# Sharing the softmax normalisation of the attention rows between VectorE and GpSimd

A Trainium2 kernel in raw Bass, reviewed for correctness before it was run.

## The reference

~~~python
import numpy as np
import jax
import jax.numpy as jnp
def _softmax(x, axis=-1):
    return jax.nn.softmax(x, axis=axis)
def _gelu(x):
    return jax.nn.gelu(x, approximate=True)
def _silu(x):
    return jax.nn.silu(x)
def _sigmoid(x):
    return jax.nn.sigmoid(x)
def _layernorm(x, axis=-1, eps=1e-05):
    m = jnp.mean(x, axis=axis, keepdims=True)
    v = jnp.var(x, axis=axis, keepdims=True)
    return (x - m) / jnp.sqrt(v + eps)
def _scatter_add(tgt, idx, src, axis=0):
    return tgt.at[idx].add(src)
def _segment_sum(src, seg, n):
    return jax.ops.segment_sum(src, seg, n)
kernel_name = 'mk_conv_seq_d1_conv_nchw256_r4_248427'
def setup_inputs(seed: int=0):
    np.random.seed(seed)
    _w = jnp.asarray
    def _rec_inputs():
        import jax
        import jax.numpy as jnp
        _gk = jax.random.key(seed)
        x = 7.22e-05 + 1 * jax.random.normal(jax.random.fold_in(_gk, 1), (8, 64, 16, 16), jnp.float32)
        return x
    x = _rec_inputs()
    def _L0_conv_setup():
        import jax, jax.numpy as jnp
        import numpy as np
        EPS = 1e-05
        GROUPS = 32
        def group_norm(x, w, b):
            B, C, H, W = x.shape
            g = GROUPS
            xr = x.reshape(B, g, C // g, H * W)
            mean = xr.mean(axis=(2, 3), keepdims=True)
            var = xr.var(axis=(2, 3), keepdims=True)
            h = ((xr - mean) / jnp.sqrt(var + EPS)).reshape(B, C, H, W)
            return h * w[None, :, None, None] + b[None, :, None, None]
        key = jax.random.key(seed)
        ks = jax.random.split(key, 7)
        B, C, H, W = (8, 64, 16, 16)
        d = C // 8
        x = jax.random.normal(ks[0], (B, C, H, W), dtype=jnp.float32)
        norm_w = 1.0 + 0.1 * jax.random.normal(ks[1], (C,), dtype=jnp.float32)
        norm_b = 0.1 * jax.random.normal(ks[2], (C,), dtype=jnp.float32)
        s = 1.0 / np.sqrt(C)
        Wq = jax.random.normal(ks[3], (d, C), dtype=jnp.float32) * s
        Wk = jax.random.normal(ks[4], (d, C), dtype=jnp.float32) * s
        Wv = jax.random.normal(ks[5], (C, C), dtype=jnp.float32) * s
        Wproj = jax.random.normal(ks[6], (C, C), dtype=jnp.float32) * s
        gamma = jnp.full((1,), 0.5, dtype=jnp.float32)
        return {'x': x, 'norm_w': norm_w, 'norm_b': norm_b, 'Wq': Wq, 'Wk': Wk, 'Wv': Wv, 'Wproj': Wproj, 'gamma': gamma}
    _L0_conv_all = _L0_conv_setup()
    _L0_conv_in = {k: v for k, v in _L0_conv_all.items() if k in ('norm_w', 'norm_b', 'Wq', 'Wk', 'Wv', 'Wproj', 'gamma')}
    del _L0_conv_all
    return {'x': x, 'L0_conv_norm_w': _L0_conv_in['norm_w'], 'L0_conv_norm_b': _L0_conv_in['norm_b'], 'L0_conv_Wq': _L0_conv_in['Wq'], 'L0_conv_Wk': _L0_conv_in['Wk'], 'L0_conv_Wv': _L0_conv_in['Wv'], 'L0_conv_Wproj': _L0_conv_in['Wproj'], 'L0_conv_gamma': _L0_conv_in['gamma']}
def reference(x, L0_conv_norm_w, L0_conv_norm_b, L0_conv_Wq, L0_conv_Wk, L0_conv_Wv, L0_conv_Wproj, L0_conv_gamma):
    import jax
    import jax.numpy as jnp
    def _L0_conv_ref(x, norm_w, norm_b, Wq, Wk, Wv, Wproj, gamma):
        import jax, jax.numpy as jnp
        import numpy as np
        EPS = 1e-05
        GROUPS = 32
        def group_norm(x, w, b):
            B, C, H, W = x.shape
            g = GROUPS
            xr = x.reshape(B, g, C // g, H * W)
            mean = xr.mean(axis=(2, 3), keepdims=True)
            var = xr.var(axis=(2, 3), keepdims=True)
            h = ((xr - mean) / jnp.sqrt(var + EPS)).reshape(B, C, H, W)
            return h * w[None, :, None, None] + b[None, :, None, None]
        B, C, H, W = x.shape
        N = H * W
        h = group_norm(x, norm_w, norm_b)
        hf = h.reshape(B, C, N)
        d = Wq.shape[0]
        q = jnp.einsum('dc,bcn->bnd', Wq, hf)
        k = jnp.einsum('dc,bcn->bdn', Wk, hf)
        v = jnp.einsum('oc,bcn->bno', Wv, hf)
        scale = d ** (-0.5)
        attn = jax.nn.softmax(jnp.einsum('bnd,bdm->bnm', q, k) * scale, axis=-1)
        out = jnp.einsum('bnm,bmo->bno', attn, v)
        out = out.transpose(0, 2, 1).reshape(B, C, H, W)
        proj = jnp.einsum('oc,bchw->bohw', Wproj, out)
        return x + gamma[0] * proj
    def _gn(v, G=32, eps=1e-05):
        B_, C_, H_, W_ = v.shape
        g = v.reshape(B_, G, C_ // G, H_, W_)
        m = jnp.mean(g, axis=(2, 3, 4), keepdims=True)
        s = jnp.var(g, axis=(2, 3, 4), keepdims=True)
        return ((g - m) / jnp.sqrt(s + eps)).reshape(v.shape)
    def _ln_c(v, eps=1e-06):
        m = jnp.mean(v, axis=1, keepdims=True)
        s = jnp.var(v, axis=1, keepdims=True)
        return (v - m) / jnp.sqrt(s + eps)
    def _ln_t(v, eps=1e-05):
        m = jnp.mean(v, axis=-1, keepdims=True)
        s = jnp.var(v, axis=-1, keepdims=True)
        return (v - m) / jnp.sqrt(s + eps)
    def _to_tokens(v):
        B_, C_, H_, W_ = v.shape
        return v.reshape(B_, C_, H_ * W_).transpose(0, 2, 1)
    def _from_tokens(t, like):
        B_, C_, H_, W_ = like.shape
        return t.transpose(0, 2, 1).reshape(B_, C_, H_, W_)
    x = _L0_conv_ref(x, L0_conv_norm_w, L0_conv_norm_b, L0_conv_Wq, L0_conv_Wk, L0_conv_Wv, L0_conv_Wproj, L0_conv_gamma)
    return x
_drawn_inputs = setup_inputs
def setup_inputs(seed=0):
    import zlib
    import numpy as np
    out = dict(_drawn_inputs(seed))
    spreads = {}
    factors = {'L0_conv_norm_w': 2.878}
    for name, (base, spread) in spreads.items():
        noise = np.random.default_rng([zlib.crc32(name.encode()), seed]).standard_normal(out[name].shape)
        drawn = base * np.exp(spread * noise) if base else spread * noise
        out[name] = jnp.asarray(drawn.astype(out[name].dtype))
    for name, factor in factors.items():
        out[name] = (out[name] * factor).astype(out[name].dtype)
    return out
~~~

## The kernel before

This version passed the check below.

~~~python
from contextlib import ExitStack
import concourse.bass as bass
from concourse import mybir
ALU = mybir.AluOpType
ACT = mybir.ActivationFunctionType
AX_X = mybir.AxisListType.X
F32 = mybir.dt.float32
F32R = mybir.dt.float32r
BF16 = mybir.dt.bfloat16
B, C, HH, WW = 8, 64, 16, 16
N = HH * WW
GROUPS = 32
CPG = C // GROUPS
D = C // 8
EPS = 1e-5
SCALE = float(D) ** -0.5
P = 128
PAIRS = B // 2
QUADS = B // 4
PARTS = 4
ROWS = PARTS * D
NH = N // P
NORM_W, NORM_B, GAMMA, QMASK, KMASK = range(5)
WQ = KMASK + 1
WK = WQ + 2 * ROWS
WV = WK + 2 * ROWS
WPROJ = WV + P
PACK_COLS = WPROJ + P
NORMED_BY_POOL = ()
COPIED_BY_DVE = (1,4)
WARM = (3968, 768, 896, 384)
def build_attention(nc, x, pack, out):
    x_pairs = x.rearrange("(j s) c n -> j (s c) n", s=2)
    out_pairs = out.rearrange("(j s) c n -> j (s c) n", s=2)
    with ExitStack() as ctx:
        def sb(name, shape, dt=F32):
            return ctx.enter_context(nc.sbuf_tensor(name, shape, dt))
        def bank(name):
            return ctx.enter_context(nc.psum_tensor(name, [P, 512], F32))
        def sem(name):
            return ctx.enter_context(nc.semaphore(name))
        X = sb("X", [P, PAIRS, N])
        par = sb("par", [P, PACK_COLS])
        zeros = sb("zeros", [P, 512], BF16)
        neg_half_g = sb("neg_half_g", [P, P])
        ident = sb("ident", [P, P])
        exponent = sb("exponent", [P, 2])
        warm_exp = sb("warm_exp", [P, 1])
        stats = sb("stats", [P, PAIRS, 6])
        mv = sb("mv", [P, PAIRS, 2])
        dev = sb("dev", [P, PAIRS])
        dev2 = sb("dev2", [P, PAIRS])
        var = sb("var", [P, PAIRS])
        neg_mean = sb("neg_mean", [P, PAIRS])
        rstd = sb("rstd", [P, PAIRS])
        mul = sb("mul", [P, PAIRS])
        XC = sb("XC", [P, PAIRS, N])
        H = sb("H", [P, PAIRS, N])
        WU = sb("WU", [P, P])
        QKhi = sb("QKhi", [P, QUADS, 2 * N], F32R)
        Qs = sb("Qs", [P, QUADS, N], F32R)
        Ks = sb("Ks", [P, QUADS, N], F32R)
        WQS = sb("WQS", [P, 2 * ROWS])
        U = sb("U", [P, PAIRS, NH, P])
        negmax = sb("negmax", [P, B, NH])
        den = sb("den", [P, B, NH])
        rec = sb("rec", [P, B, NH])
        E = sb("E", [P, B, NH, N])
        A = sb("A", [P, B, NH, N])
        AT = sb("AT", [P, B, NH, N])
        Y = sb("Y", [P, PAIRS, N])
        bank_t = [bank("t0"), bank("t1")]
        bank_q, bank_k = bank_t
        bank_s = [bank(f"s{i}") for i in range(4)]
        bank_u = bank("bank_u")
        bank_o = bank("bank_o")
        bank_gn = [bank_s[3], bank_s[2]]
        bank_m = bank_o
        last = PAIRS - 1
        outputs = [(p, slice(0, N), (bank_o, bank_u)[p % 2]) for p in range(last)]
        outputs += [(last, slice(0, P), bank_u), (last, slice(P, N), bank_o)]
        x_in = [sem(f"x_in{j}") for j in range(PAIRS)]
        par_in = sem("par_in")
        zeros_set, neg_g_set, ident_set = sem("zeros_set"), sem("neg_g_set"), sem("ident_set")
        exponent_set, wq_scaled, pool_chain = sem("exponent_set"), sem("wq_scaled"), sem("pool_chain")
        stats_done, mv_done, group_stats = sem("stats_done"), sem("mv_done"), sem("group_stats")
        dev_done, dev2_done, var_done, neg_mean_done = sem("dev_done"), sem("dev2_done"), sem("var_done"), sem("neg_mean_done")
        rstd_done, mul_done = sem("rstd_done"), sem("mul_done")
        center_even, center_odd = sem("center_even"), sem("center_odd")
        h_even, h_act = sem("h_even"), sem("h_act")
        wu_ready, wu_kept = sem("wu_ready"), sem("wu_kept")
        qk_ready, qk_high, qk_stacked = sem("qk_ready"), sem("qk_high"), sem("qk_stacked")
        u_ready, u_kept = sem("u_ready"), sem("u_kept")
        s_ready, max_done, exp_done = sem("s_ready"), sem("max_done"), sem("exp_done")
        rec_done, normed = sem("rec_done"), [sem("normed0"), sem("normed1")]
        turned, at_even, at_odd = sem("turned"), sem("at_even"), sem("at_odd")
        pv_ready = sem("pv_ready")
        y_done, y_out = sem("y_done"), sem("y_out")
        block = ctx.enter_context(nc.Block())
        @block.sync
        def _(sp):
            for j in (0, 2):
                sp.dma_start(X[:, j, :], x_pairs[j]).then_inc(x_in[j], 16)
            for j in range(last):
                sp.wait_ge(y_done, j + 1)
                sp.dma_start(out_pairs[j], Y[:, j, :]).then_inc(y_out, 16)
            for h in range(NH):
                tokens = slice(h * P, (h + 1) * P)
                sp.wait_ge(y_done, PAIRS + h)
                sp.dma_start(out_pairs[last][:, tokens], Y[:, last, tokens]).then_inc(y_out, 16)
            sp.wait_ge(y_out, 16 * (last + NH))
        @block.gpsimd
        def _(pool):
            nc.gpsimd.memset(ident[:], 0.0).then_inc(pool_chain, 1)
            nc.gpsimd.memset(neg_half_g[:], -1.0 / CPG).then_inc(pool_chain, 1)
            pool.wait_ge(pool_chain, 1)
            nc.gpsimd.affine_select(out=ident[:], in_=ident[:], compare_op=ALU.not_equal, fill=1.0, base=0,
                                    pattern=[[-1, P]], channel_multiplier=1).then_inc(ident_set, 1)
            blocks = neg_half_g[:].rearrange("p (g c) -> p g c", c=CPG)
            pool.wait_ge(pool_chain, 2)
            nc.gpsimd.affine_select(out=blocks, in_=blocks, compare_op=ALU.is_ge, fill=0.0, base=0,
                                    pattern=[[-CPG, P // CPG], [0, CPG]], channel_multiplier=1).then_inc(pool_chain, 1)
            pool.wait_ge(pool_chain, 3)
            nc.gpsimd.affine_select(out=blocks, in_=blocks, compare_op=ALU.is_ge, fill=0.0, base=CPG - 1,
                                    pattern=[[CPG, P // CPG], [0, CPG]], channel_multiplier=-1).then_inc(neg_g_set, 1)
            nc.gpsimd.memset(exponent[:], -0.5).then_inc(exponent_set, 1)
            pool.wait_ge(exponent_set, 1)
            for q in range(QUADS):
                two = slice(2 * q, 2 * q + 2)
                pool.wait_ge(var_done, q + 1)
                nc.gpsimd.tensor_tensor(rstd[:, two], var[:, two], exponent[:], ALU.pow).then_inc(rstd_done, 1)
                if q == 0:
                    pool.wait_ge(par_in, 16)
                    nc.gpsimd.tensor_scalar(WQS[:], par[:, WQ:WQ + 2 * ROWS], SCALE, None,
                                            ALU.mult).then_inc(wq_scaled, 1)
            pool.wait_ge(mul_done, 2)
            pool.wait_ge(center_even, 2)
            nc.gpsimd.tensor_scalar(H[:, 2, :], XC[:, 2, :], mul[:, 2:3], par[:, NORM_B:NORM_B + 1], ALU.mult,
                                    ALU.add).then_inc(h_even, 1)
            for b, h in NORMED_BY_POOL:
                pool.wait_ge(rec_done, b + 1)
                nc.gpsimd.tensor_scalar(A[:, b, h, :], E[:, b, h, :], rec[:, b, h:h + 1], None,
                                        ALU.mult).then_inc(normed[h], 1)
        @block.scalar
        def _(act):
            for j in (1, 3):
                act.dma_start(X[:, j, :], x_pairs[j]).then_inc(x_in[j], 16)
            act.dma_start(par[:], pack).then_inc(par_in, 16)
            act.wait_ge(zeros_set, 1)
            nc.scalar.activation(warm_exp[:], zeros[:, 0:1], ACT.Exp)
            def keep_high(q, t):
                act.wait_ge(qk_ready, 2 * q + t + 1)
                nc.scalar.copy(QKhi[:, q, t * N:(t + 1) * N], (bank_q, bank_k)[t][:, 0:N]).then_inc(qk_high, 1)
            def norm_odd(q):
                j = 2 * q + 1
                act.wait_ge(mul_done, q + 1)
                act.wait_ge(center_odd, q + 1)
                act.wait_ge(par_in, 16)
                nc.scalar.activation(H[:, j, :], XC[:, j, :], ACT.Identity, bias=par[:, NORM_B:NORM_B + 1],
                                     scale=mul[:, j:j + 1]).then_inc(h_act, 1)
            def center(q):
                j = 2 * q + 1
                act.wait_ge(x_in[j], 16)
                act.wait_ge(neg_mean_done, q + 1)
                nc.scalar.activation(XC[:, j, :], X[:, j, :], ACT.Identity,
                                     bias=neg_mean[:, j:j + 1]).then_inc(center_odd, 1)
            def keep_u(q):
                act.wait_ge(u_ready, q + 1)
                nc.scalar.copy(U[:, 2 * q:2 * q + 2, :, :].rearrange("p j h c -> p (j h c)"), bank_u[:]).then_inc(u_kept, 1)
            def exps(b):
                act.wait_ge(max_done, b + 1)
                for h in range(NH):
                    nc.scalar.activation(E[:, b, h, :], bank_s[b % 4][:, h * N:(h + 1) * N], ACT.Exp,
                                         bias=negmax[:, b, h:h + 1], accum_out=den[:, b, h:h + 1]).then_inc(exp_done, 1)
            def keep_turned(b):
                act.wait_ge(turned, b + 1)
                nc.scalar.copy(AT[:, b, :, :].rearrange("p m n -> p (m n)"),
                               bank_t[b % 2][:]).then_inc((at_even, at_odd)[b % 2], 1)
            def keep_wu():
                act.wait_ge(wu_ready, 1)
                nc.scalar.activation(WU[:], bank_m[:, 0:P], ACT.Copy,
                                     scale=par[:, GAMMA:GAMMA + 1]).then_inc(wu_kept, 1)
            center(0)
            keep_wu()
            norm_odd(0)
            center(1)
            keep_high(0, 0)
            keep_high(0, 1)
            norm_odd(1)
            keep_u(0)
            exps(0)
            exps(1)
            keep_u(1)
            for b in range(2, B):
                exps(b)
                if b - 2 not in COPIED_BY_DVE:
                    keep_turned(b - 2)
            keep_turned(B - 2)
        @block.vector
        def _(dve):
            nc.vector.memset(zeros[:], 0.0).then_inc(zeros_set, 1)
            def channel_stats(j):
                dve.wait_ge(x_in[j], 16)
                nc.vector.bn_stats(stats[:, j, :], X[:, j, :]).then_inc(stats_done, 1)
            def channel_mean_var(j):
                dve.wait_ge(stats_done, j + 1)
                nc.vector.bn_aggr(mv[:, j, :], stats[:, j, :]).then_inc(mv_done, 1)
            def of_quad(q):
                return slice(2 * q, 2 * q + 2), bank_gn[q][:, 0:4].rearrange("p (j t) -> p t j", t=2)
            def group_deviation(q):
                two, neg = of_quad(q)
                dve.wait_ge(group_stats, q + 1)
                nc.vector.tensor_tensor(dev[:, two], neg[:, 0, :], mv[:, two, 0], ALU.add).then_inc(dev_done, 1)
                nc.vector.tensor_copy(neg_mean[:, two], neg[:, 0, :]).then_inc(neg_mean_done, 1)
                dve.wait_ge(dev_done, q + 1)
                nc.vector.tensor_tensor(dev2[:, two], dev[:, two], dev[:, two], ALU.mult).then_inc(dev2_done, 1)
            def group_var(q):
                two, neg = of_quad(q)
                dve.wait_ge(dev2_done, q + 1)
                nc.vector.scalar_tensor_tensor(out=var[:, two], in0=dev2[:, two], scalar=EPS, in1=neg[:, 1, :],
                                               op0=ALU.add, op1=ALU.subtract).then_inc(var_done, 1)
            def center(q):
                j = 2 * q
                dve.wait_ge(neg_mean_done, q + 1)
                nc.vector.tensor_scalar(XC[:, j, :], X[:, j, :], neg_mean[:, j:j + 1], None,
                                        ALU.add).then_inc(center_even, 1)
            def factor(q):
                two = slice(2 * q, 2 * q + 2)
                if q == 0:
                    dve.wait_ge(par_in, 16)
                dve.wait_ge(rstd_done, q + 1)
                nc.vector.tensor_scalar(mul[:, two], rstd[:, two], par[:, NORM_W:NORM_W + 1], None,
                                        ALU.mult).then_inc(mul_done, 1)
            def norm_first():
                dve.wait_ge(center_even, 1)
                dve.wait_ge(mul_done, 1)
                nc.vector.tensor_scalar(H[:, 0, :], XC[:, 0, :], mul[:, 0:1], par[:, NORM_B:NORM_B + 1], ALU.mult,
                                        ALU.add).then_inc(h_even, 1)
            def keep_high(q, t):
                dve.wait_ge(qk_ready, 2 * q + t + 1)
                nc.vector.tensor_copy(QKhi[:, q, t * N:(t + 1) * N], (bank_q, bank_k)[t][:, 0:N]).then_inc(qk_high, 1)
            def stack(q, t):
                dst, src, mask = ((Qs, bank_q, QMASK), (Ks, bank_k, KMASK))[t]
                dve.wait_ge(qk_high, 2 * q + t + 1)
                nc.vector.scalar_tensor_tensor(out=dst[:, q, :], in0=QKhi[:, q, t * N:(t + 1) * N].bitcast(F32),
                                               scalar=par[:, mask:mask + 1], in1=src[:, 0:N],
                                               op0=ALU.mult, op1=ALU.add).then_inc(qk_stacked, 1)
            def row_max(b):
                dve.wait_ge(s_ready, b + 1)
                nc.vector.tensor_reduce(negmax[:, b, :], bank_s[b % 4][:].rearrange("p (h m) -> p h m", h=NH),
                                        AX_X, ALU.max, negate=True).then_inc(max_done, 1)
            def reciprocal(b):
                dve.wait_ge(exp_done, NH * (b + 1))
                nc.vector.reciprocal(rec[:, b, :], den[:, b, :]).then_inc(rec_done, 1)
            def normalize(b):
                dve.wait_ge(rec_done, b + 1)
                for h in range(NH):
                    if (b, h) not in NORMED_BY_POOL:
                        nc.vector.tensor_scalar(A[:, b, h, :], E[:, b, h, :], rec[:, b, h:h + 1], None,
                                                ALU.mult).then_inc(normed[h], 1)
            def keep_turned(b):
                dve.wait_ge(turned, b + 1)
                nc.vector.tensor_copy(AT[:, b, :, :].rearrange("p m n -> p (m n)"), bank_t[b % 2][:]).then_inc((at_even, at_odd)[b % 2], 1)
            def residual(n):
                p, tokens, bank = outputs[n]
                dve.wait_ge(pv_ready, n + 1)
                nc.vector.tensor_tensor(Y[:, p, tokens], bank[:, tokens], X[:, p, tokens],
                                        ALU.add).then_inc(y_done, 1)
            channel_stats(0)
            channel_stats(1)
            channel_mean_var(0)
            channel_mean_var(1)
            channel_stats(2)
            group_deviation(0)
            group_var(0)
            center(0)
            channel_stats(3)
            channel_mean_var(2)
            channel_mean_var(3)
            factor(0)
            norm_first()
            group_deviation(1)
            group_var(1)
            center(1)
            factor(1)
            stack(0, 0)
            stack(0, 1)
            row_max(0)
            row_max(1)
            keep_high(1, 0)
            keep_high(1, 1)
            stack(1, 0)
            stack(1, 1)
            for b in range(B):
                reciprocal(b)
                if b + 2 < B:
                    row_max(b + 2)
                normalize(b)
                if b - 1 in COPIED_BY_DVE:
                    keep_turned(b - 1)
                if b % 2 == 1 and b >= 5:
                    residual(b // 2 - 2)
            keep_turned(B - 1)
            residual(last - 1)
            for h in range(NH):
                residual(last + h)
        @block.tensor
        def _(pe):
            pe.wait_ge(zeros_set, 1)
            def keep_warm(stage, bank):
                left = WARM[stage]
                while left > 0:
                    n = min(left, 512)
                    nc.tensor.matmul(bank[:, 0:n], zeros[:, 0:P], zeros[:, 0:n], start=True, stop=True)
                    left -= n
            def weights_u():
                pe.wait_ge(par_in, 16)
                nc.tensor.matmul(bank_m[:, 0:P], par[:, WV:WV + P], par[:, WPROJ:WPROJ + P], start=True,
                                 stop=True).then_inc(wu_ready, 1)
            def group_stats_of(q):
                if q == 0:
                    pe.wait_ge(neg_g_set, 1)
                pe.wait_ge(mv_done, 2 * q + 2)
                nc.tensor.matmul(bank_gn[q][:, 0:4], neg_half_g[:],
                                 mv[:, 2 * q:2 * q + 2, :].rearrange("p j t -> p (j t)"), start=True,
                                 stop=True).then_inc(group_stats, 1)
            def project_qk(q):
                if q == 0:
                    pe.wait_ge(wq_scaled, 1)
                pe.wait_ge(h_even, q + 1)
                pe.wait_ge(h_act, q + 1)
                if q >= 1:
                    pe.wait_ge(qk_stacked, 2 * q)
                for dst, w in ((bank_q, WQS[:]), (bank_k, par[:, WK:WK + 2 * ROWS])):
                    for i, j in enumerate((2 * q, 2 * q + 1)):
                        mm = nc.tensor.matmul(dst[2 * ROWS * i:2 * ROWS * (i + 1), 0:N], w, H[:, j, :], start=True, stop=True)
                    mm.then_inc(qk_ready, 1)
            def project_u(q):
                if q == 0:
                    pe.wait_ge(wu_kept, 1)
                else:
                    pe.wait_ge(u_kept, q)
                for i, j in enumerate((2 * q, 2 * q + 1)):
                    for h in range(NH):
                        k = (i * NH + h) * P
                        mm = nc.tensor.matmul(bank_u[:, k:k + P], H[:, j, h * P:(h + 1) * P], WU[:], start=True,
                                              stop=True)
                mm.then_inc(u_ready, 1)
            def scores_by_query(p):
                if p % 2 == 0:
                    pe.wait_ge(qk_stacked, p + 2)
                for b in (2 * p, 2 * p + 1):
                    if p >= 2:
                        pe.wait_ge(exp_done, NH * (b - 3))
                    r = ROWS * (b % 4)
                    for h in range(NH):
                        mm = nc.tensor.matmul(bank_s[b % 4][:, h * N:(h + 1) * N],
                                              Qs[r:r + ROWS, b // 4, h * P:(h + 1) * P], Ks[r:r + ROWS, b // 4, :],
                                              start=True, stop=True)
                    mm.then_inc(s_ready, 1)
            def turn_attention(b):
                if b == 0:
                    pe.wait_ge(ident_set, 1)
                    pe.wait_ge(qk_stacked, 2 * QUADS)
                if b >= 2:
                    pe.wait_ge((at_even, at_odd)[b % 2], b // 2)
                for h in range(NH):
                    pe.wait_ge(normed[h], b + 1)
                    for m in range(NH):
                        mm = nc.tensor.transpose(bank_t[b % 2][:, m * N + h * P:m * N + (h + 1) * P],
                                                 A[:, b, h, m * P:(m + 1) * P], ident[:])
                mm.then_inc(turned, 1)
            def weigh_values(n):
                p, tokens, bank = outputs[n]
                pe.wait_ge(at_even, p + 1)
                pe.wait_ge(at_odd, p + 1)
                if p % 2 == 0:
                    pe.wait_ge(u_kept, p // 2 + 1)
                if n == 0:
                    pe.wait_ge(wu_kept, 1)
                if n == 1:
                    pe.wait_ge(u_kept, QUADS)
                if n >= 2:
                    pe.wait_ge(y_done, n - 1)
                for m in range(NH):
                    for i in range(2):
                        mm = nc.tensor.matmul(bank[i * C:(i + 1) * C, tokens], U[:, p, m, i * C:(i + 1) * C],
                                              AT[:, 2 * p + i, m, tokens], start=(m == 0), stop=(m == NH - 1))
                mm.then_inc(pv_ready, 1)
            keep_warm(0, bank_s[0])
            group_stats_of(0)
            keep_warm(1, bank_s[0])
            weights_u()
            keep_warm(2, bank_s[0])
            group_stats_of(1)
            keep_warm(3, bank_s[0])
            project_qk(0)
            project_u(0)
            scores_by_query(0)
            project_qk(1)
            project_u(1)
            scores_by_query(1)
            for p in range(PAIRS):
                if p + 2 < PAIRS:
                    scores_by_query(p + 2)
                turn_attention(2 * p)
                if p == last:
                    turn_attention(2 * p + 1)
                if p >= 1:
                    weigh_values(p - 1)
                if p < last:
                    turn_attention(2 * p + 1)
            for h in range(NH):
                weigh_values(last + h)
def pack_parameters(norm_w, norm_b, Wq, Wk, Wv, Wproj, gamma, np):
    pack = np.zeros((P, PACK_COLS), np.float32)
    part = (np.arange(P) % ROWS) // D
    pack[:, QMASK] = np.where(part >= 2, -1.0, 0.0)
    pack[:, KMASK] = np.where(part % 2 == 1, -1.0, 0.0)
    for s in range(2):
        rows = slice(s * C, (s + 1) * C)
        pack[rows, NORM_W], pack[rows, NORM_B] = norm_w, norm_b
        for part in range(PARTS):
            k = s * ROWS + part * D
            pack[rows, WQ + k:WQ + k + D] = Wq.T
            pack[rows, WK + k:WK + k + D] = Wk.T
        pack[rows, WV + s * C:WV + (s + 1) * C] = Wv
        pack[rows, WPROJ + s * C:WPROJ + (s + 1) * C] = Wproj.T
    pack[:, GAMMA] = gamma[0]
    return pack
def kernel(x, L0_conv_norm_w, L0_conv_norm_b, L0_conv_Wq, L0_conv_Wk, L0_conv_Wv, L0_conv_Wproj, L0_conv_gamma):
    import numpy as np
    import concourse.bacc as bacc
    from concourse.bass_utils import run_bass_kernel_spmd
    x = np.ascontiguousarray(x).reshape(B, C, N)
    pack = pack_parameters(*(np.asarray(v) for v in (L0_conv_norm_w, L0_conv_norm_b, L0_conv_Wq, L0_conv_Wk,
                                                      L0_conv_Wv, L0_conv_Wproj, L0_conv_gamma)), np)
    nc = bacc.Bacc("TRN2", target_bir_lowering=False, num_devices=1)
    arrays = {"x_dram": x, "pack_dram": pack}
    args = [nc.dram_tensor(name, v.shape, F32, kind="ExternalInput").ap() for name, v in arrays.items()]
    out = nc.dram_tensor("out_dram", (B, C, N), F32, kind="ExternalOutput").ap()
    build_attention(nc, *args, out)
    got = run_bass_kernel_spmd(nc, [arrays], core_ids=[0])
    return got.results[0]["out_dram"].reshape(B, C, HH, WW)
~~~

## The change

The change hands three of the sixteen softmax normalisation multiplies, the second query half of batches 1, 3 and 5, to GpSimd, which is idle once the group norm is done. VectorE keeps the other thirteen, so its loop of reciprocals, row maxima, normalisations and copies becomes shorter. The existing `NORMED_BY_POOL` table drives both engines: GpSimd runs the listed pairs after `rec_done`, and VectorE skips them. TensorE goes on waiting for each half through its own `normed[h]` counter.

~~~diff
--- before.py
+++ after.py
@@ -25,9 +25,9 @@
 WK = WQ + 2 * ROWS
 WV = WK + 2 * ROWS
 WPROJ = WV + P
 PACK_COLS = WPROJ + P
-NORMED_BY_POOL = ()
+NORMED_BY_POOL = ((1,1),(3,1),(5,1))
 COPIED_BY_DVE = (1,4)
 WARM = (3968, 768, 896, 384)
 def build_attention(nc, x, pack, out):
     x_pairs = x.rearrange("(j s) c n -> j (s c) n", s=2)
~~~

## The check

The check is the build for the chip, then a run in the instruction-level simulator with its race detector on. The run must end, and the outputs must be finite and agree with the reference within bounds. The ways it can end:

A. it passes
B. a data race: two accesses to the same memory (SBUF, PSUM or DRAM) that nothing orders, a PSUM bank conflict among them
C. a semaphore race: a wait that different increments can meet, or an increment or clear that is not ordered with a wait and can change what the wait sees
D. deadlock or hang: instructions wait on each other for ever, whether the build finds the cycle, the simulator stops, or the run times out
E. NaN or inf turns up in an output or on the way
F. wrong values: finite, but they differ from the reference by more than the check allows
G. a read of memory that was never written or still holds another tile's data, or an access out of bounds
H. the build refuses the kernel: no space, an operand or instruction that the hardware rules do not allow, or a check of the builder such as low-precision accumulation
I. the chip stops the program with an error

## The review, before the run

**What changes.** GpSimd now runs `tensor_scalar(A[:, b, h, :], E[:, b, h, :], rec[:, b, h:h + 1], ...)` for (1,1), (3,1) and (5,1). VectorE skips those three. Everything else is as in the passing version.

**Operands and build.** All GpSimd operands are in SBUF, so the no-PSUM rule holds. The instruction form, with one [P,1] pointer scalar and no second operand, is close to forms this engine already runs for `H` and `WQS`. No new storage is needed.

**GpSimd inputs.** `pool.wait_ge(rec_done, b + 1)` covers `rec`, which only VectorE writes. VectorE waited on `exp_done` before `reciprocal(b)`, so `E` is ordered transitively. Safe.

**Output buffer.** Each `A[:, b, h, :]` is written once and never reused, so there is no write-after-write or write-after-read hazard. Safe.

**Counts.** `normed[0]` still gets eight VectorE increments. `normed[1]` gets five from VectorE (b = 0, 2, 4, 6, 7) and three from GpSimd (b = 1, 3, 5), eight in all. The waits go from 1 to 8. GpSimd's waits depend only on VectorE progress that never needs GpSimd's new results first. No deadlock.

**Who meets each wait on `normed[1]`.** This is the place that deserves the least trust. TensorE runs `pe.wait_ge(normed[h], b + 1)`, which identifies the batch only if the increments arrive in batch order. They now come from two engines.

- Wait for 1 (b = 0): GpSimd's b = 1 needs `rec_done` 2. VectorE issues `reciprocal(1)` after `normalize(0)`, so this one is ordered.
- Wait for 2 (b = 1): the intended increments are VectorE b = 0 and GpSimd b = 1. The rival is VectorE b = 2.
  - VectorE b = 2 needs `exp_done` 6 and `rec_done` 3, and `row_max(4)` comes before it, needing `s_ready` 5.
  - `exps(2)` on ScalarE comes before `keep_turned(0)`. `s_ready` 5 comes from `scores_by_query(2)`, which TensorE issues before `turn_attention(0)`.
  - `keep_turned(1)` on VectorE, which would wait for `turned` 2, stands after `normalize(2)`.
  - So nothing makes VectorE b = 2 wait for GpSimd b = 1. The count can reach 2 from b = 0 and b = 2, and TensorE could then transpose an unwritten `A[:, 1, 1, :]`.
- Wait for 4 (b = 3): the rival is VectorE b = 4. It needs `exps(4)`, which precedes `keep_turned(2)`, and `row_max(6)`, fed by `scores_by_query(3)` ahead of `turn_attention(2)`. Neither depends on `turn_attention(3)`. Unordered again.
- Wait for 6 (b = 5): the rival is VectorE b = 6. `keep_turned(4)`, `residual(0)` and ScalarE's `keep_turned(3)` reach only `turned` 5. Nothing requires batch 5 to be turned. Unordered again.

**Comparison with the other shared counters.** `at_even` and `at_odd` are also raised by two engines, but each later copy waits on `turned`. TensorE raises that only after its own wait for the earlier copy of the same parity. `h_even` is ordered because GpSimd's part waits for `mul_done` 2, which VectorE raises after `norm_first`. `normed[1]` has no such chain.

**Likely timing.** After `reciprocal(1)`, VectorE still has `row_max(3)`, half of `normalize(1)`, `reciprocal(2)` and `row_max(4)` before its rival increment. GpSimd has one 256-column multiply to do. It probably finishes first, so values would probably be right and no NaN read. That is timing rather than ordering, and a race detector that asks which increments can meet a wait should object.

**Numerics.** The arithmetic is the same fp32 multiply by the reciprocal. No concern.

Chances: A 10%, B 7%, C 79%, D 1%, E 1%, F 0.5%, G 1%, H 0.4%, I 0.1%.

Forecast: C

## The result

The version failed with a semaphore race.

~~~text
SemaphoreRace: PE (I-360) waits for semaphore $136 normed1 >= 2, which can be met by Pool (I-89) (incremented it to 2) and also by DVE (I-239) (incremented it to 3): on hardware the wait may pass after either.
~~~

## The repair

A later version passed the same check. Against the failing version:

~~~diff
--- before.py
+++ after.py
@@ -27,6 +27,7 @@
 WPROJ = WV + P
 PACK_COLS = WPROJ + P
 NORMED_BY_POOL = ((1,1),(3,1),(5,1))
+NORMED_BY_DVE = [(b, h) for b in range(B) for h in range(NH) if (b, h) not in NORMED_BY_POOL]
 COPIED_BY_DVE = (1,4)
 WARM = (3968, 768, 896, 384)
 def build_attention(nc, x, pack, out):
@@ -92,7 +93,7 @@
         qk_ready, qk_high, qk_stacked = sem("qk_ready"), sem("qk_high"), sem("qk_stacked")
         u_ready, u_kept = sem("u_ready"), sem("u_kept")
         s_ready, max_done, exp_done = sem("s_ready"), sem("max_done"), sem("exp_done")
-        rec_done, normed = sem("rec_done"), [sem("normed0"), sem("normed1")]
+        rec_done, normed_dve, normed_pool = sem("rec_done"), sem("normed_dve"), sem("normed_pool")
         turned, at_even, at_odd = sem("turned"), sem("at_even"), sem("at_odd")
         pv_ready = sem("pv_ready")
         y_done, y_out = sem("y_done"), sem("y_out")
@@ -140,7 +141,7 @@
             for b, h in NORMED_BY_POOL:
                 pool.wait_ge(rec_done, b + 1)
                 nc.gpsimd.tensor_scalar(A[:, b, h, :], E[:, b, h, :], rec[:, b, h:h + 1], None,
-                                        ALU.mult).then_inc(normed[h], 1)
+                                        ALU.mult).then_inc(normed_pool, 1)
         @block.scalar
         def _(act):
             for j in (1, 3):
@@ -257,7 +258,7 @@
                 for h in range(NH):
                     if (b, h) not in NORMED_BY_POOL:
                         nc.vector.tensor_scalar(A[:, b, h, :], E[:, b, h, :], rec[:, b, h:h + 1], None,
-                                                ALU.mult).then_inc(normed[h], 1)
+                                                ALU.mult).then_inc(normed_dve, 1)
             def keep_turned(b):
                 dve.wait_ge(turned, b + 1)
                 nc.vector.tensor_copy(AT[:, b, :, :].rearrange("p m n -> p (m n)"), bank_t[b % 2][:]).then_inc((at_even, at_odd)[b % 2], 1)
@@ -365,7 +366,10 @@
                 if b >= 2:
                     pe.wait_ge((at_even, at_odd)[b % 2], b // 2)
                 for h in range(NH):
-                    pe.wait_ge(normed[h], b + 1)
+                    if (b, h) in NORMED_BY_POOL:
+                        pe.wait_ge(normed_pool, NORMED_BY_POOL.index((b, h)) + 1)
+                    else:
+                        pe.wait_ge(normed_dve, NORMED_BY_DVE.index((b, h)) + 1)
                     for m in range(NH):
                         mm = nc.tensor.transpose(bank_t[b % 2][:, m * N + h * P:m * N + (h + 1) * P],
                                                  A[:, b, h, m * P:(m + 1) * P], ident[:])
~~~

## Which parts matter

Each of these was run through the same check:

- only the part of the repair at lines 30 to 30 (from `COPIED_BY_DVE = (1,4)`) of the failing version: failed with a semaphore race, as before

## Why

The fault is one counter raised by two engines whose increments are not all kept in batch order. After the change, `normed[1]` is raised by VectorE in `normalize(b)` for b = 0, 2, 4, 6, 7. It is raised by GpSimd in the `NORMED_BY_POOL` loop for b = 1, 3, 5. Each engine uses `.then_inc(normed[h], 1)`.

TensorE reads the counter with `pe.wait_ge(normed[h], b + 1)` in `turn_attention(b)`. By itself, that shows batch b done for every b only if the n-th increment always belongs to batch n − 1.

The message can be counted out.

- The first increment is VectorE's b = 0. GpSimd's first increment waits for `rec_done` 2, and `reciprocal(1)` stands after `normalize(0)`.
- In the simulated run GpSimd came next and took the counter to 2. This was its first increment, so it was (1,1).
- VectorE's next increment took it to 3. This was VectorE's second on this counter, so it was (2,1).

The wait in question, `normed1 >= 2`, belongs to `turn_attention(1)` at h = 1.

VectorE's (2,1) needs `reciprocal(2)`, hence `exps(2)`, and comes after `row_max(4)`, hence `scores_by_query(2)`. TensorE issues those scores before `turn_attention(0)`. ScalarE's `exps(2)` precedes its `keep_turned(0)`. VectorE's own `keep_turned(1)` comes after `normalize(2)`.

So no chain makes (2,1) wait until GpSimd has finished (1,1), or until TensorE has passed its wait. Had (2,1) come first, the counter would have reached 2 with `A[:, 1, 1, :]` not yet fully written.

In the version before, `NORMED_BY_POOL` was empty. VectorE alone raised both counters, in program order, and the same wait was sound.

The cure is to give each counter one writer. In the repair GpSimd raises only `normed_pool` and VectorE only `normed_dve`. TensorE picks the counter and the value by the pair's place in that engine's own list:

- (1,0) waits for `normed_dve` 3.
- (1,1) waits for `normed_pool` 1.
- (2,0) waits for `normed_dve` 4.

`NORMED_BY_DVE` lists the pairs with b outer and h inner, which is the order in which `normalize` runs them. Each value therefore names one definite instruction. This orders the transpose after its real producer, so it removes the fault and does not merely quiet the check.

The new semaphore declarations, the two changed `then_inc` targets and the changed waits depend on one another, since `normed` no longer exists. The `NORMED_BY_DVE` line only supplies the wait values. Run alone it failed as before, because nothing in that version reads it.

Merging VectorE's two halves into one counter is not what cures the fault. Keeping `normed[0]` and `normed[1]` for VectorE alone, beside `normed_pool` for GpSimd, with the second counted over VectorE's own pairs, should do as well (not run).

The tool stopped at the wait for 2. By reading, the waits for 4 and 6 have the same gap, with (4,1) and (6,1) as rivals. No run shows those separately.

## On a chip

It could do harm: if VectorE's (2,1) finished before GpSimd's (1,1), TensorE could pass its wait and transpose stale `A[:, 1, 1, :]`, and batch 1 would then come out wrong. The Trainium skill's overview says the engines run in parallel and synchronise only through semaphores, and its SBUF page says a VectorE instruction in a 2-port mode can block GpSimd for its whole length, so GpSimd may be late. In the simulated run GpSimd arrived first, and no chip run is shown.

## The review in hindsight

The review named the fault and chose the right letter. The deciding step was to ask what else could take `normed[1]` to 2, and then to follow VectorE's b = 2 back through `exps(2)`, `row_max(4)` and `scores_by_query(2)` without finding a link to GpSimd's b = 1. Its guess that GpSimd would probably finish first agrees with the message, which shows Pool taking the counter to 2 and DVE to 3.

Two details were loose. "GpSimd's waits depend only on VectorE progress that never needs GpSimd's new results first" is too strong. `reciprocal(3)` stands after VectorE's `keep_turned(1)`, which waits for `turned` 2 and so is meant to depend on GpSimd's (1,1). There is still no cycle, because (1,1) is earlier in GpSimd's own order and does not need (3,1).

The timing list also left out VectorE's (2,0) multiply, which comes before the rival (2,1). Neither slip touches the verdict.

## What to carry to other kernels

When work is moved from one engine to another, look at every counter that both engines now raise. A total that adds up is not enough: for each wait value, ask which other increment could supply it if the intended one is late, and find the chain that forbids this. If there is none, give each engine its own counter and wait for that engine's own running count, after checking that its increments come in program order, which DMA completions need not do. A run in which the increments happen to arrive in the right order does not make the wait sound.
